# A change to a kernel

A Trainium2 kernel in raw Bass. Each change is traced through the code before it is run; then its result is given, and at the end why.

## The kernel

This version passes the check below. Parts that the changes do not touch are left out, as marked.

~~~python
from contextlib import ExitStack
import concourse.bass as bass
from concourse import mybir
F32 = mybir.dt.float32
F16 = mybir.dt.float16
BF16 = mybir.dt.bfloat16
I16 = mybir.dt.int16
I32 = mybir.dt.int32
ALU = mybir.AluOpType
ACT = mybir.ActivationFunctionType
AX = mybir.AxisListType
P = 128
EPS = 1e-05
SLOPE = 0.2
BIG = 1e30
TINY = 1e-30
NORMAL = 1024.0
class Link:
    def __init__(self, eng, sem):
        self.eng, self.sem, self.base, self.k = eng, sem, 0, 0
    def loop(self, i, per):
        self.start, self.per = self.base + self.k, per
        self.base = self.start + i * per
        self.k = 0
    def end_loop(self, n):
        assert self.k == self.per, (self.k, self.per)
        self.base, self.k = self.start + n * self.per, 0
    def settle(self):
        self.eng.wait_ge(self.sem, self.base + self.k)
    def __call__(self, ins, wait=True):
        ins.then_inc(self.sem, 1)
        self.k += 1
        if wait:
            self.eng.wait_ge(self.sem, self.base + self.k)
def build(nc, x, src, dst, typ, wf, wb, wloop, bf, bb, bself, w1, att_src, att_dst, b1, out):
    N, D = x.shape
    H, F_HEAD = att_src.shape
    R = wf.shape[0]
    E = src.shape[0]
    NB = -(-N // P)
    HALF = 8
    STEP = 2 * HALF
    ET = -(-E // (P * STEP)) * STEP
    ITS = ET // STEP
    EC = ET + STEP
    STEPS = 2 * ITS + 2
    TG = -(-ET // P)
    T = -(-(E // P + NB) // 16) * 16
    TH = T // 2
    TQ = T // 16
    IT2 = T // 16
    ARENA = 85120 // 4
    WREG = max(R * 2 * D, NB * D, 2 * T * H)
    SB = 7
    assert NB % SB == 0
    OB = 8
    OG = (NB - 1) // OB
    FULL = E // P
    REST = E - FULL * P
    with ExitStack() as ctx:
        def sb(name, shape, dt):
            return ctx.enter_context(nc.sbuf_tensor(name, shape, dt))
        def sem(name):
            return ctx.enter_context(nc.semaphore(name))
        bank = [ctx.enter_context(nc.psum_tensor(f"bank{i}", [P, 512], F32)) for i in range(8)]
# ... lines 66 to 75 left out
        def carve(at, shape, dt):
# ... lines 77 to 80 left out
            words = -(-n * size // 4)
            assert at % 4 == 0 and at // 4 + words <= ARENA, (at, words)
            v = arena[:, at // 4:at // 4 + words]
            if dt != F32:
# ... lines 85 to 129 left out
        def seen_of(h, u):
            return seen[:, h, :].rearrange("p (b t) -> p b t", t=HALF)[:, :, u]
# ... lines 132 to 140 left out
        pen, at1 = carve(at1, [TQ * P], BF16)
        lastT, at1 = carve(at1, [TQ * P], F16)
        assert at1 <= 4 * NB * (D + H) + 4 * 16 * D
        wreg = sb("wreg", [P, WREG], F32)
        x_all = wreg[:, 0:NB * D].rearrange("p (b d) -> p b d", d=D)
        wrel = wreg[:, 0:R * 2 * D].rearrange("p (r c o) -> p r c o", c=2, o=D)
        asrc = wreg[:, 0:T * H]
        smax = wreg[:, T * H:2 * T * H]
        asrc3 = asrc.rearrange("p (t h) -> p t h", h=H)
        smax3 = smax.rearrange("p (t h) -> p t h", h=H)
        sidx = [sb(f"sidx{s}", [P, T], I32) for s in range(2)]
        sloc = [sb(f"sloc{s}", [P, T], F16) for s in range(2)]
        sblk = [sb(f"sblk{s}", [P, T], I16) for s in range(2)]
        deg = [sb(f"deg{s}", [P, NB], F32) for s in range(2)]
        inv = [sb(f"inv{s}", [P, NB], F32) for s in range(2)]
        has = [sb(f"has{s}", [P, NB], F32) for s in range(2)]
        stats = sb("stats", [P, SB, 6], F32)
        mvs = sb("mvs", [P, SB, 2], F32)
        mv = sb("mv", [P, NB, 2], F32)
        rstd = sb("rstd", [P, NB], F32)
        mv2 = mv[:, :, :].rearrange("p b j -> p (b j)")
        eps = sb("eps", [P, 1], F32)
        minus1 = sb("minus1", [P, 1], F32)
        xin = sb("xin", [P, D], F32)
        xh = sb("xh", [P, D], F32)
        hT = sb("hT", [P, 2, P], F32)
        stage = sb("stage", [P, 2, 4 * D], F32)
        wl = sb("wl", [P, 2, D], F32)
        bias_rows = sb("bias_rows", [P, 4, D], F32)
        w1x = sb("w1x", [P, 2, D + 2 * H], F32)
        grow = sb("grow", [P, D + 2 * H], F32)
        asn = sb("asn", [P, NB, H], F32)
        tab = sb("tab", [P, NB, 2 * H], F32)
        tab2 = tab[:, :, :].rearrange("p b j -> p (b j)")
        macc = sb("macc", [P, NB * H], F32)
        gm = sb("gm", [P, 1], F32)
        gmd = sb("gmd", [P, H], F32)
        att_rows = sb("att_rows", [P, 2, D], F32)
        selfst = sb("selfst", [P, D], F32)
        gsel8 = sb("gsel8", [P, P], F32)
        gmin_part = sb("gmin_part", [P, 1], F32)
        gmin_row = sb("gmin_row", [P, H], F32)
        idxst = sb("idxst", [P, 2, HALF], I32)
        ast = sb("ast", [P, 16, H], F32)
        score = sb("score", [P, 16, H], F32)
        rden = sb("rden", [P, NB, H], F32)
        stg = sb("stg", [P, 2, P], F32)
        def scratch(name, shape):
            return nc.dram_tensor(name, shape, F32, kind="Internal").ap()
        xpad = scratch("xpad", (NB * P, D))
        xself = scratch("xself", (NB * P, D))
        hTd = scratch("hTd", (NB * P, 2 * P))
        table = [scratch(f"table{s}", (NB * P * R, D)) for s in range(2)]
        x1d = scratch("x1d", (NB * P, D))
        gtab = scratch("gtab", (NB * P, D))
        stab = scratch("stab", (NB * P, H))
        consts = sem("consts")
        pads_set = sem("pads_set")
        loaded = sem("loaded")
        nat_ready = sem("nat_ready")
        col_psum = sem("col_psum")
        col_taken = sem("col_taken")
        dv = sem("dv")
        a_oh = sem("a_oh")
        a_used = sem("a_used")
        a_done = sem("a_done")
        b_cnt = sem("b_cnt")
        b_tot = sem("b_tot")
        s_oh = sem("s_oh")
        s_tr = sem("s_tr")
        s_trcopied = sem("s_trcopied")
        s_c = sem("s_c")
        s_h = sem("s_h")
        s_g = sem("s_g")
        s_eq = sem("s_eq")
        s_rk = sem("s_rk")
        s_pos = sem("s_pos")
        p_oh = sem("p_oh")
        p_used = sem("p_used")
        p_done = sem("p_done")
        p_taken = sem("p_taken")
        x_all_in = sem("x_all_in")
        x_all_zero = sem("x_all_zero")
        x_stored = sem("x_stored")
        w_in = sem("w_in")
        wb_in = sem("wb_in")
        stats_read = sem("stats_read")
        var_ready = sem("var_ready")
        std_ready = sem("std_ready")
        xin_in = sem("xin_in")
        xin_used = sem("xin_used")
        xh_ready = sem("xh_ready")
        xT_psum = sem("xT_psum")
        hT_ready = sem("hT_ready")
        hT_out = sem("hT_out")
        hT_in = sem("hT_in")
        hT_again = sem("hT_again")
        loop_psum = sem("loop_psum")
        self_ready = sem("self_ready")
        self_out = sem("self_out")
        rel_psum = sem("rel_psum")
        rel_copied = sem("rel_copied")
        tend_ready = sem("tend_ready")
        tend_psum = sem("tend_psum")
        tend_cmp = sem("tend_cmp")
        blk_psum = sem("blk_psum")
        blk_taken = sem("blk_taken")
        s_read = sem("s_read")
        s_rank = sem("s_rank")
        acc_in = sem("acc_in")
        idx_copied = sem("idx_copied")
        rows_free = sem("rows_free")
        oh_ready = sem("oh_ready")
        agg_done = sem("agg_done")
        acc_free = sem("acc_free")
        x1_ready = sem("x1_ready")
        x1_out = sem("x1_out")
        n_xh = sem("n_xh")
        n_T = sem("n_T")
        n_hT = sem("n_hT")
        n_psum = sem("n_psum")
        n_grow = sem("n_grow")
        n_out = sem("n_out")
        n_used = sem("n_used")
        gm_T = sem("gm_T")
        gm_ready = sem("gm_ready")
        gm_mm = sem("gm_mm")
        asrc_all = sem("asrc_all")
        f_stage = sem("f_stage")
        f_T = sem("f_T")
        f_copied = sem("f_copied")
        b_stage = sem("b_stage")
        b_T = sem("b_T")
        b_copied = sem("b_copied")
        m_max = sem("m_max")
        m_psum = sem("m_psum")
        tab_ready = sem("tab_ready")
        l_T = sem("l_T")
        l_ohT = sem("l_ohT")
        l_look = sem("l_look")
        l_sc = sem("l_sc")
        l_exp = sem("l_exp")
        x1_in = sem("x1_in")
        fin = sem("fin")
        out_done = sem("out_done")
        pace = sem("pace")
        idx_ready = sem("idx_ready")
        w_all = sem("w_all")
        msg_ready = sem("msg_ready")
        fin_start = sem("fin_start")
        gathered = [sem(f"gathered{u}") for u in range(16)]
        stage_sem = [[sem(f"table_out{s}_{j}") for j in range(2)] for s in range(2)]
        NG = TG * 3
        def load_blocks(engine, s, t):
            return nc.values_load_multi_w_load_instructions(
                sblk[s][0:1, bass.ds(t, HALF)], engines=[engine], min_val=0, max_val=NB - 1,
                skip_runtime_bounds_check_because="made from at most NB - 1 comparisons")[1]
        block = ctx.enter_context(nc.Block())
        @block.sync
        def _(sp):
            sp.wait_ge(pads_set, 1)
            g = FULL // P
            for j, a in enumerate((dst, src, typ)):
                sp.dma_start(nat[:, j, 0:g, :], a[0:g * P * P].rearrange("(g t p) -> t g p", t=P, p=P)).then_inc(loaded, 16)
                sp.dma_start(nat[0:FULL - g * P, j, g, :], a[g * P * P:FULL * P].rearrange("(t p) -> t p", p=P)).then_inc(loaded, 16)
                sp.dma_start(nat[FULL - g * P:FULL - g * P + 1, j, g, 0:REST], a[FULL * P:E].rearrange("(t p) -> t p", t=1)).then_inc(loaded, 16)
            sp.wait_ge(x_all_zero, 1)
            full_rows = (NB - 1) * P
            sp.dma_start(x_all[:, 0:NB - 1, :], x[0:full_rows, :].rearrange("(b p) d -> p b d", p=P)).then_inc(x_all_in, 16)
            sp.dma_start(x_all[0:N - full_rows, NB - 1, :], x[full_rows:N, :]).then_inc(x_all_in, 16)
            sp.dma_start(wl[:, :, :], wloop.rearrange("(c i) o -> i c o", i=P)).then_inc(w_all, 16)
            sp.dma_start(w1x[:, :, 0:D], w1.rearrange("(c i) o -> i c o", i=P)).then_inc(w_all, 16)
            for j, b in enumerate((bself, bf, bb, b1)):
                sp.dma_start(bias_rows[:, j, :], b.partition_broadcast(P)).then_inc(w_all, 16)
            for j, b in enumerate((att_src, att_dst)):
                sp.dma_start(att_rows[:, j, :], b.rearrange("h f -> (h f)").partition_broadcast(P)).then_inc(w_all, 16)
            sp.wait_ge(x_all_in, 32)
            sp.dma_start(xpad.rearrange("(b p) d -> p b d", p=P), x_all[:, :, :]).then_inc(x_stored, 16)
            sp.wait_ge(x_stored, 16)
            sp.wait_ge(stats_read, NB)
            sp.dma_start(wrel, wf.rearrange("r (c i) o -> i r c o", i=P)).then_inc(w_in, 16)
            def table_rows(s, it):
                rows_of = table[s].rearrange("(n r) d -> n (r d)", r=R)
                for j in range(4):
                    sp.wait_ge(rel_copied, 8 * (s * NB + it) + 2 * (j + 1))
                    sp.dma_start(rows_of[bass.ds(it * P, P), j * 4 * D:(j + 1) * 4 * D], stage[:, j % 2, :]).then_inc(stage_sem[s][j % 2], 16)
            def load_x(it):
                sp.wait_ge(xin_used, it + 1)
                sp.dma_start(xin[:, :], xpad[bass.ds(it * P, P), :]).then_inc(xin_in, 16)
            def store_block(it, last):
                sp.wait_ge(hT_ready, it + 1)
                sp.dma_start(hTd[bass.ds(it * P, P), :], hT[:, :, :].rearrange("p c n -> p (c n)")).then_inc(hT_out, 16)
                if not last:
                    load_x(it + 1)
                sp.wait_ge(self_ready, it + 1)
                sp.dma_start(xself[bass.ds(it * P, P), :], selfst[:, :]).then_inc(self_out, 16)
                table_rows(0, it)
            load_x(0)
            with sp.Fori(0, NB - 1) as it:
                store_block(it, False)
            store_block(NB - 1, True)
            sp.wait_ge(rel_psum, 8 * NB)
            sp.dma_start(wrel, wb.rearrange("r (c i) o -> i r c o", i=P)).then_inc(wb_in, 16)
            sp.wait_ge(hT_out, 16 * (NB + 1))
            sp.wait_ge(p_taken, 2)
            sp.wait_ge(self_out, 16 * (NB + 1))
            sp.dma_start(acc0.rearrange("p (b d) -> p b d", d=D), xself.rearrange("(b p) d -> p b d", p=P)).then_inc(acc_in, 16)
            def load_hT(it):
                sp.wait_ge(hT_again, it + 1)
                sp.dma_start(xin[:, :], hTd[bass.ds(it * P, P), :]).then_inc(hT_in, 16)
            load_hT(0)
            with sp.Fori(0, NB - 1) as it:
                load_hT(it + 1)
                table_rows(1, it)
            table_rows(1, NB - 1)
            sp.wait_ge(x1_ready, 1)
            sp.dma_start(x1d.rearrange("(b p) d -> p b d", p=P), acc0.rearrange("p (b d) -> p b d", d=D)).then_inc(x1_out, 16)
            with sp.Fori(0, NB) as it:
                sp.wait_ge(n_grow, it + 1)
                sp.dma_start(gtab[bass.ds(it * P, P), :], grow[:, 0:D]).then_inc(n_out, 16)
                sp.dma_start(stab[bass.ds(it * P, P), :], grow[:, D:D + H]).then_inc(n_out, 16)
            sp.wait_ge(fin_start, 1)
            sp.wait_ge(x1_out, 16)
            sp.dma_start(x_all[:, :, :], x1d.rearrange("(b p) d -> p b d", p=P)).then_inc(x1_in, 16)
            for g in range(OG):
                sp.wait_ge(fin, g + 1)
                sp.dma_start(out[g * OB * P:(g + 1) * OB * P, :].rearrange("(b p) d -> p b d", p=P), x_all[:, g * OB:(g + 1) * OB, :]).then_inc(out_done, 16)
            sp.wait_ge(fin, OG + 1)
            sp.dma_start(out[full_rows:N, :], x_all[0:N - full_rows, NB - 1, :]).then_inc(out_done, 16)
            sp.wait_ge(out_done, 16 * (OG + 1))
        @block.gpsimd
        def _(pool):
            link = Link(pool, consts)
            pool.iota(iota_row[:, :], pattern=[[1, T]], base=0, channel_multiplier=0, allow_small_or_imprecise_dtypes=True).then_inc(consts, 1)
            pool.iota(iota_part[:, :], pattern=[[0, 1]], base=0, channel_multiplier=1, allow_small_or_imprecise_dtypes=True).then_inc(consts, 1)
            link.base = 2
            link(pool.memset(ident16[:, :], 0.0))
            link(pool.affine_select(out=ident16[:, :], in_=ident16[:, :], compare_op=ALU.not_equal, fill=1.0, base=0, pattern=[[-1, P]], channel_multiplier=1))
            link(pool.memset(ident32[:, :], 0.0))
            link(pool.affine_select(out=ident32[:, :], in_=ident32[:, :], compare_op=ALU.not_equal, fill=1.0, base=0, pattern=[[-1, P]], channel_multiplier=1))
            link(pool.memset(before16[:, :], 0.0))
            link(pool.affine_select(out=before16[:, :], in_=before16[:, :], compare_op=ALU.is_gt, fill=-1.0, base=0, pattern=[[1, P]], channel_multiplier=-1))
            link(pool.memset(above32[:, :], 1.0))
            link(pool.affine_select(out=above32[:, :], in_=above32[:, :], compare_op=ALU.is_gt, fill=0.0, base=0, pattern=[[1, P]], channel_multiplier=-1))
            link(pool.memset(ones32[:, :], 1.0))
            link(pool.memset(zero16[:, :], 0.0))
            link(pool.memset(ones16[:, :], 1.0))
            link(pool.memset(oblkT[:, :, :], 0.0))
            def gather(k, from_table, to, idx, free):
                with pool.Fori(0, IT2) as it:
                    for h in range(2):
                        half = 2 * (k * IT2 + it) + h
                        pool.wait_ge(free, half + 1)
                        pool.sem_inc(pace, 1)
                        pool.tensor_copy(idxst[:, h, :], idx[:, bass.ds(it * 16 + h * HALF, HALF)]).then_inc(idx_copied, 1)
                        pool.wait_ge(idx_copied, half + 1)
                        pool.sem_inc(pace, 1)
                        for u in range(HALF):
                            pool.indirect_dma_start(to(h * HALF + u), None, from_table,
                                                    bass.IndirectOffsetOnAxis(idxst[:, h, u:u + 1], 0)).then_inc(gathered[h * HALF + u], 16)
            pool.wait_ge(p_taken, 2)
            for s in range(2):
                for q in range(2):
                    pool.wait_ge(stage_sem[s][q], 16 * (2 * NB + 1))
                gather(s, table[s], lambda u: rows[:, u, 0:D], sidx[s], rows_free)
            pool.wait_ge(n_out, 32 * NB + 32)
            pool.wait_ge(idx_ready, 1)
            gather(2, stab, lambda u: ast[:, u, :], sidx[0], rows_free)
            pool.wait_ge(b_stage, TQ)
            gather(3, gtab, lambda u: rows[:, u, :], sidx[0], rows_free)
        NCONST = 14
        @block.scalar
        def _(act):
            for n in range(NG):
                act.wait_ge(col_psum, n + 1)
                nc.scalar.copy(col[:, n // TG, (n % TG) * P:(n % TG + 1) * P], bank[n % 2][:, 0:P]).then_inc(col_taken, 1)
            act.wait_ge(var_ready, 1)
            nc.scalar.activation(rstd[:, :], mv[:, :, 1], ACT.Sqrt, bias=eps[:, 0:1]).then_inc(std_ready, 1)
            act.wait_ge(consts, NCONST)
            act.sem_inc(hT_out, 16)
            for s in range(2):
                for q in range(2):
                    act.sem_inc(stage_sem[s][q], 16)
            def relation_rows(s, it, groups, b0):
                for g in groups:
                    n = 8 * (s * NB + it) + g
                    if g % 2 == 0:
                        act.wait_ge(stage_sem[s][g // 2 % 2], 16 * (2 * it + g // 4 + 1))
                        act.sem_inc(pace, 1)
                    act.wait_ge(rel_psum, n + 1)
                    nc.scalar.copy(stage[:, g // 2 % 2, (g % 2) * 2 * D:(g % 2 + 1) * 2 * D], bank[b0 + g % 2][:, :]).then_inc(rel_copied, 1)
            for s in range(2):
                def turned(n, h):
                    hs = slice(h * HALF, (h + 1) * HALF)
                    act.wait_ge(s_tr, s * (STEPS - 1) + n + 1)
                    nc.scalar.copy(olocT16[:, hs, :], bank[0][:, :].bitcast(F16).rearrange("p (t e) -> p t e", e=P)).then_inc(s_trcopied, 1)
                    nc.scalar.copy(oblkT[0:NB, hs, :], bank[1][0:NB, :].bitcast(F16).rearrange("p (t e) -> p t e", e=P)).then_inc(s_trcopied, 1)
                turned(0, 0)
                with act.Fori(0, ITS) as it:
                    for h in range(2):
                        n = 2 * it + h + 1
                        turned(n, (h + 1) % 2)
                        if h == 0 and s == 0:
                            act.wait_ge(hT_out, 16 * (it + 1))
                            act.wait_ge(xT_psum, it + 1)
                            nc.scalar.activation(hT[:, :, :], bank[6][:, 0:2 * P].rearrange("p (c n) -> p c n", n=P), ACT.Relu).then_inc(hT_ready, 1)
                        act.wait_ge(s_rank, s * 2 * ITS + n)
                        for c in range(2):
                            act.wait_ge(s_eq, 2 * (s * 2 * ITS + n) + c - 1)
                            nc.scalar.activation(equal[:, 4 * c:4 * c + 4, :], bank[4 + c][:, :].rearrange("p (t e) -> p t e", e=P), ACT.Relu,
                                                 bias=minus1[:, 0:1]).then_inc(s_rk, 1)
                        if s == 0:
                            relation_rows(0, it, range(4 * h, 4 * h + 4), 6)
            act.sem_inc(hT_again, 1)
            with act.Fori(0, NB) as it:
                act.wait_ge(hT_in, 16 * (it + 1))
                act.wait_ge(rel_psum, 8 * (NB + it))
                nc.scalar.copy(hT[:, :, :].rearrange("p c n -> p (c n)"), xin[:, :]).then_inc(hT_again, 1)
                relation_rows(1, it, range(8), 0)
            act.wait_ge(var_ready, 2)
            nc.scalar.activation(rstd[:, :], mv[:, :, 1], ACT.Sqrt, bias=eps[:, 0:1]).then_inc(std_ready, 1)
            act.sem_inc(n_out, 32)
            with act.Fori(0, NB) as it:
                act.wait_ge(n_T, it + 1)
                nc.scalar.activation(hT[:, :, :], bank[0][:, 0:2 * P].rearrange("p (c n) -> p c n", n=P), ACT.Relu).then_inc(n_hT, 1)
                act.wait_ge(n_out, 32 * (it + 1))
                act.sem_inc(pace, 1)
                act.wait_ge(n_psum, it + 1)
                nc.scalar.copy(grow[:, :], bank[1][:, 0:D + 2 * H]).then_inc(n_grow, 1)
            with act.Fori(0, IT2) as it:
                for h in range(2):
                    for u in range(h * HALF, (h + 1) * HALF):
                        act.wait_ge(gathered[u], 16 * (2 * IT2 + it + 1))
                    act.sem_inc(pace, 1)
                    nc.scalar.copy(asrc[:, bass.ds(it * 16 * H + h * HALF * H, HALF * H)],
                                   ast[:, h * HALF:(h + 1) * HALF, :].rearrange("p t h -> p (t h)")).then_inc(asrc_all, 1)
                    act.wait_ge(asrc_all, 2 * it + h + 1)
                    act.sem_inc(rows_free, 1)
            act.wait_ge(gm_ready, 1)
            with act.Fori(0, TQ) as q:
                act.wait_ge(f_T, q + 1)
                act.sem_inc(pace, 1)
                nc.scalar.activation(segmax[:, bass.ds(q * P, P)], bank[0][:, 0:P], ACT.Identity, bias=gmin_part[:, 0:1]).then_inc(f_copied, 1)
                nc.scalar.copy(locT[:, bass.ds(q * P, P)], bank[0][:, P:2 * P]).then_inc(f_copied, 1)
            with act.Fori(0, TQ) as q:
                act.wait_ge(b_T, q + 1)
                act.sem_inc(pace, 1)
                nc.scalar.copy(smax.rearrange("p (k q h) -> p q k h", q=TQ, h=H)[:, bass.ds(q, 1), :, :],
                               bank[1][:, 0:P].rearrange("p (q k h) -> p q k h", q=1, h=H)).then_inc(b_copied, 1)
            with act.Fori(0, IT2) as it:
                for h in range(2):
                    for q in range(2):
                        act.wait_ge(l_T, 2 * (2 * it + h) + q + 1)
                        nc.scalar.copy(ohT[:, h * HALF + 4 * q:h * HALF + 4 * q + 4, :], bank[q][:, :].rearrange("p (t e) -> p t e", e=P)).then_inc(l_ohT, 1)
                    act.wait_ge(l_sc, 2 * it + h + 1)
                    w8 = score[:, h * HALF:(h + 1) * HALF, :]
                    nc.scalar.activation(w8, w8, ACT.Exp).then_inc(l_exp, 1)
        @block.tensor
        def _(pe):
            pe.wait_ge(consts, NCONST)
            pe.wait_ge(nat_ready, 1)
            for n in range(NG):
                if n >= 2:
                    pe.wait_ge(col_taken, n - 1)
                nc.tensor.transpose(bank[n % 2][:, 0:P], natf[:, n // TG, n % TG, :], ident32[:, :]).then_inc(col_psum, 1)
            pe.wait_ge(col_taken, NG)
            def relations(s, it, groups, b0):
                for g in groups:
                    n = 8 * (s * NB + it) + g
                    if g > 1 or s == 1:
                        pe.wait_ge(rel_copied, n - 1)
                    for c in range(2):
                        mm = nc.tensor.matmul(bank[b0 + g % 2][:, :], hT[:, c, :], wrel[:, 2 * g:2 * g + 2, c, :], start=(c == 0), stop=(c == 1))
                    mm.then_inc(rel_psum, 1)
            pe.sem_inc(a_used, 2)
            pe.sem_inc(p_used, 4)
            for s in range(2):
                if s:
                    pe.wait_ge(p_taken, s)
                nc.tensor.matmul(bank[6][:, 0:NB], zero16[:, 0:P], zero16[:, 0:NB], start=True, stop=False)
                with pe.Fori(0, ITS) as it:
                    for h in range(2):
                        step = 2 * (s * ITS + it) + h
                        pe.wait_ge(a_oh, (HALF + 1) * (step + 1))
                        for u in range(h * HALF, h * HALF + HALF):
                            mm = nc.tensor.matmul(bank[6][:, 0:NB], oloc[:, u, :], oblk[:, u, :], start=False, stop=False)
                        mm.then_inc(a_used, 1)
                nc.tensor.matmul(bank[6][:, 0:NB], zero16[:, 0:P], zero16[:, 0:NB], start=False, stop=True).then_inc(a_done, 1)
                pe.wait_ge(b_cnt, s + 1)
                nc.tensor.matmul(bank[7][:, 0:NB], ones32[:, :], cnt[:, :], start=True, stop=True).then_inc(b_tot, 1)
                nc.tensor.matmul(bank[7][:, 64:64 + NB], above32[:, :], cnt[:, :], start=True, stop=True).then_inc(b_tot, 1)
                pe.wait_ge(tend_ready, s + 1)
                nc.tensor.transpose(bank[4][0:NB, 0:P], tend[:, :], ident32[:, :]).then_inc(tend_psum, 1)
                pe.wait_ge(tend_cmp, s + 1)
                for c in range(2):
                    mm = nc.tensor.matmul(bank[4 + c][:, 0:TH], ones16[0:NB - 1, :], blkT[0:NB - 1, c * TH:(c + 1) * TH], start=True, stop=True)
                mm.then_inc(blk_psum, 1)
                pe.wait_ge(blk_taken, 2 * (s + 1))
                def turn(n, h):
                    hs = [h * HALF + u for u in range(HALF)]
                    pe.wait_ge(s_oh, (HALF + 1) * (s * STEPS + n + 1) - 1)
                    t16 = bank[0][:, :].bitcast(F16).rearrange("p (t e) -> p t e", e=P)
                    b16 = bank[1][:, :].bitcast(F16).rearrange("p (t e) -> p t e", e=P)
                    for u in range(HALF):
                        nc.tensor.transpose(t16[:, u, :], oloc[:, hs[u], :], ident16[:, :])
                    pe.wait_ge(s_oh, (HALF + 1) * (s * STEPS + n + 1))
                    pe.sem_inc(pace, 1)
                    for u in range(HALF):
                        mm = nc.tensor.transpose(b16[0:NB, u, :], oblk[:, hs[u], :], ident16[:, :])
                    mm.then_inc(s_tr, 1)
                    for u in range(HALF):
                        counts = bank[2][:, 0:NB * HALF].rearrange("p (b t) -> p b t", t=HALF)[:, :, u]
                        mm = nc.tensor.matmul(counts, oloc[:, hs[u], :], oblk[:, hs[u], :], start=True, stop=True)
                    mm.then_inc(s_c, 1)
                turn(0, 0)
                if s == 0:
                    pe.wait_ge(w_in, 16)
                    pe.wait_ge(w_all, 16 * 8)
                    pe.sem_inc(s_rank, 1)
                    pe.sem_inc(s_rk, 2)
                    pe.sem_inc(s_read, 1)
                with pe.Fori(0, ITS) as it:
                    for h in range(2):
                        n = 2 * it + h + 1
                        last = s * 2 * ITS + n
                        pe.wait_ge(s_trcopied, 2 * (s * (STEPS - 1) + n))
                        pe.wait_ge(s_h, s * (STEPS - 1) + n)
                        turn(n, (h + 1) % 2)
                        if h == 0 and s == 0:
                            pe.wait_ge(xh_ready, it + 1)
                            for c in range(2):
                                mm = nc.tensor.transpose(bank[6][:, c * P:(c + 1) * P], xh[:, c * P:(c + 1) * P], ident32[:, :])
                            mm.then_inc(xT_psum, 1)
                        pe.wait_ge(s_rk, 2 * (last - 1) + 2)
                        for u in range(HALF):
                            o = bank[4 + u // 4][:, (u % 4) * P:(u % 4 + 1) * P]
                            q = h * HALF + u
                            nc.tensor.matmul(o, olocT16[:, q, :], olocT16[:, q, :], start=True, stop=False)
                            nc.tensor.matmul(o, oblkT[:, q, :], oblkT[:, q, :], start=False, stop=False)
                            mm = nc.tensor.matmul(o, ident16[:, :], before16[:, :], start=False, stop=True)
                            if u % 4 == 3:
                                mm.then_inc(s_eq, 1)
                        pe.wait_ge(s_read, last)
                        for u in range(HALF):
                            q = h * HALF + u
                            o = bank[3][:, u * NB:(u + 1) * NB]
                            parts = [place16[:, 2 * h + 1, :], place16[:, 2 * h + 1, :], place16[:, 2 * h, :]]
                            if u:
                                parts.append(seen_of(h, u - 1))
                            for j, part in enumerate(parts):
                                nc.tensor.matmul(o, olocT16[:, q, :], part, start=j == 0, stop=j == len(parts) - 1)
                        pe.wait_ge(s_rk, 2 * last + 2)
                        for u in range(HALF):
                            c = HALF * NB + u
                            mm = nc.tensor.matmul(bank[3][:, c:c + 1], equal[:, u, :], ones16[:, 0:1], start=True, stop=True)
                        mm.then_inc(s_g, 1)
                        pe.sem_inc(s_rank, 1)
                        if h == 0 and s == 0:
                            pe.wait_ge(hT_ready, it + 1)
                            for c in range(2):
                                mm = nc.tensor.matmul(bank[7][:, 0:D], hT[:, c, :], wl[:, c, :], start=(c == 0), stop=(c == 1))
                            mm.then_inc(loop_psum, 1)
                            pe.wait_ge(self_ready, it + 1)
                        if s == 0:
                            relations(0, it, range(4 * h, 4 * h + 4), 6)
                            if h == 1:
                                pe.wait_ge(rel_copied, 8 * (it + 1))
                pe.wait_ge(s_pos, s + 1)
                pe.wait_ge(s_trcopied, 2 * (s + 1) * (STEPS - 1))
                for c in range(2):
                    for k in range(2):
                        nc.tensor.matmul(bank[2 * k + c][:, 0:TH], zero16[:, 0:P], zero16[:, 0:TH], start=True, stop=False)
                with pe.Fori(0, ET // 4) as it:
                    for u in range(4):
                        pe.wait_ge(p_oh, 3 * (4 * (s * (ET // 4) + it) + u + 1))
                        for k in range(2):
                            for c in range(2):
                                mm = nc.tensor.matmul(bank[2 * k + c][:, 0:TH], olo[:, u, k, :], ohi[:, u, c * TH:(c + 1) * TH], start=False, stop=False)
                        mm.then_inc(p_used, 1)
                for c in range(2):
                    for k in range(2):
                        mm = nc.tensor.matmul(bank[2 * k + c][:, 0:TH], zero16[:, 0:P], zero16[:, 0:TH], start=False, stop=True)
                mm.then_inc(p_done, 1)
            def sum_tiles(k, it, nodes):
                for h in range(2):
                    half = 2 * (k * IT2 + it) + h
                    for u in range(h * HALF, (h + 1) * HALF):
                        pe.wait_ge(oh_ready, HALF * half + u % HALF + 1)
                        pe.wait_ge(gathered[u], 16 * (k * IT2 + it + 1))
                        pe.wait_ge(acc_free, 16 * (k * IT2 + it) + u + 1)
                        nc.tensor.matmul(bank[4 + u % 4][:, 0:D], oh[:, u, :], rows[:, u, 0:D], start=True, stop=True).then_inc(agg_done, 1)
                        if nodes and u % 2:
                            relations(1, it, [u // 2], 0)
                    pe.wait_ge(agg_done, 16 * (k * IT2 + it) + (h + 1) * HALF)
                    pe.sem_inc(rows_free, 1)
            pe.wait_ge(wb_in, 16)
            with pe.Fori(0, NB) as it:
                pe.wait_ge(hT_again, it + 2)
                sum_tiles(0, it, True)
            with pe.Fori(NB, IT2) as it:
                sum_tiles(0, it, False)
            with pe.Fori(0, IT2) as it:
                sum_tiles(1, it, False)
            def turn_node(it):
                pe.wait_ge(n_xh, it + 1)
                for c in range(2):
                    mm = nc.tensor.transpose(bank[0][:, c * P:(c + 1) * P], xh[:, c * P:(c + 1) * P], ident32[:, :])
                mm.then_inc(n_T, 1)
            def node_row(it, last):
                pe.wait_ge(n_hT, it + 1)
                if not last:
                    turn_node(it + 1)
                pe.wait_ge(n_used, it + 1)
                for c in range(2):
                    mm = nc.tensor.matmul(bank[1][:, 0:D + 2 * H], hT[:, c, :], w1x[:, c, :], start=(c == 0), stop=(c == 1))
                mm.then_inc(n_psum, 1)
            turn_node(0)
            with pe.Fori(0, NB - 1) as it:
                node_row(it, False)
            node_row(NB - 1, True)
            pe.wait_ge(gm_T, 1)
            nc.tensor.transpose(bank[2][0:H, 0:P], gmd[:, :], ident32[:, :]).then_inc(gm_mm, 1)
            pe.wait_ge(gm_T, 2)
            nc.tensor.matmul(bank[3][:, 0:1], gsel8[0:H, :], gm[0:H, :], start=True, stop=True).then_inc(gm_mm, 1)
            nc.tensor.matmul(bank[4][:, 0:H], ones32[0:H, :], gmd[0:H, :], start=True, stop=True).then_inc(gm_mm, 1)
            with pe.Fori(0, TQ) as q:
                pe.wait_ge(f_stage, q + 1)
                for j in range(2):
                    mm = nc.tensor.transpose(bank[0][:, j * P:(j + 1) * P], stg[:, j, :], ident32[:, :])
                mm.then_inc(f_T, 1)
            with pe.Fori(0, TQ) as q:
                pe.wait_ge(b_stage, q + 1)
                nc.tensor.transpose(bank[1][:, 0:P], stg[:, 0, :], ident32[:, :]).then_inc(b_T, 1)
            with pe.Fori(0, IT2 // 2) as it:
                for j in range(4):
                    g = 4 * it + j
                    pe.wait_ge(oh_ready, 16 * 2 * IT2 + HALF * (g + 1))
                    for u in range(HALF):
                        mm = nc.tensor.matmul(bank[2 + j][:, u * H:(u + 1) * H], four[j][:, u, :],
                                              smax[:, bass.ds((g * HALF + u) * H, H)], start=True, stop=True)
                    mm.then_inc(m_psum, 1)
            pe.wait_ge(tab_ready, 1)
            def turn_one_hots(it, h, q):
                pe.wait_ge(oh_ready, 16 * (3 * IT2 + it) + HALF * h + 4 * (q + 1))
                for u in range(4):
                    mm = nc.tensor.transpose(bank[q][:, u * P:(u + 1) * P], oh[:, h * HALF + 4 * q + u, :], ident32[:, :])
                mm.then_inc(l_T, 1)
            def look_up(it, h, blks):
                pe.wait_ge(l_ohT, 2 * (2 * it + h) + 2)
                for u in range(HALF):
                    mm = nc.tensor.matmul(bank[2 + h][:, u * 2 * H:(u + 1) * 2 * H], ohT[:, h * HALF + u, :],
                                          tab2[:, bass.ds(blks[u] * 2 * H, 2 * H)], start=True, stop=True)
                mm.then_inc(l_look, 1)
            def sum_messages(it, last):
                for h in range(2):
                    ahead = not (last and h)
                    if ahead:
                        blks = load_blocks(mybir.EngineType.PE, 0, (it + h) * 16 + (1 - h) * HALF)
                    for j in range(HALF):
                        u = h * HALF + j
                        pe.wait_ge(msg_ready, 16 * it + u + 1)
                        pe.wait_ge(acc_free, 16 * (2 * IT2 + it) + u + 1)
                        nc.tensor.matmul(bank[4 + u % 4][:, 0:D], oh[:, u, :], rows[:, u, 0:D], start=True, stop=True)
                        nc.tensor.matmul(bank[4 + u % 4][:, D:D + H], oh[:, u, :], score[:, u, :], start=True, stop=True).then_inc(agg_done, 1)
                        if ahead and j in (1, 2):
                            turn_one_hots(it + h, 1 - h, j - 1)
                        if ahead and j == 4:
                            look_up(it + h, 1 - h, blks)
                    pe.wait_ge(agg_done, 16 * (2 * IT2 + it) + (h + 1) * HALF)
# ... lines 710 to 718 left out
        def _(dve):
            V = nc.vector
# ... lines 721 to 755 left out
            for s in range(2):
# ... lines 757 to 774 left out
                def local_one_hots(t, h, done, first=0, end=HALF):
                    for u in range(first, end):
                        V.tensor_scalar(oloc[:, h * HALF + u, :], iota_row[:, 0:P], keyloc[:, bass.ds(t + u, 1)], None, ALU.is_equal).then_inc(done, 1)
                def block_one_hots(t, h, done):
                    kb = keyblk[:, bass.ds(t, HALF)].unsqueeze(2).to_broadcast([P, HALF, NB])
                    ib = iota_row[:, 0:NB].unsqueeze(1).to_broadcast([P, HALF, NB])
                    V.tensor_tensor(oblk[:, h * HALF:(h + 1) * HALF, :], ib, kb, ALU.is_equal).then_inc(done, 1)
# ... lines 782 to 804 left out
                def split_places(n, h, t, sem):
                    link(V.tensor_scalar(place_i[:, 0, :], place, 1023, None, ALU.bitwise_and), wait=False)
                    link(V.tensor_scalar(place_i[:, 1, :], place, 10, None, ALU.arith_shift_right), wait=False)
                    local_one_hots(t, 1 - h, sem, 0, 4)
                    link.settle()
                    link(V.tensor_copy(place16[:, 2 * h, :], place_i[:, 0, :]), wait=False)
                    link(V.tensor_scalar(place16[:, 2 * h + 1, :], place_i[:, 1, :], 512.0, None, ALU.mult), wait=False)
                    local_one_hots(t, 1 - h, sem, 4, HALF)
                def count_on(n, h):
                    dve.wait_ge(s_c, s * (STEPS - 1) + n + 1)
                    link(V.tensor_tensor_scan(seen[:, h, :], later, bank[2][:, 0:HALF * NB], 0.0, ALU.mult, ALU.add))
                    link(V.tensor_tensor(place, place, seen_of(h, HALF - 1), ALU.add))
                    dve.sem_inc(s_h, 1)
# ... lines 818 to 824 left out
                with dve.Fori(0, ITS) as it:
# ... lines 826 to 829 left out
                    for h in range(2):
# ... lines 831 to 838 left out
                        dve.sem_inc(s_read, 1)
                        if h == 0 and s == 0:
                            dve.wait_ge(self_out, 16 * (it + 1))
                            link(V.tensor_tensor(selfst[:, :], xin[:, :], bias_rows[:, 0, :], ALU.add))
                            dve.sem_inc(xin_used, 1)
                            dve.wait_ge(loop_psum, it + 1)
                            V.scalar_tensor_tensor(selfst[:, :], bank[7][:, 0:D], 2.0, selfst[:, :], ALU.mult, ALU.add).then_inc(self_ready, 1)
                link.end_loop(ITS)
# ... lines 847 to 880 left out
            def one_hots_ready(s, it, h, first=0, end=HALF):
                for u in range(h * HALF + first, h * HALF + end):
                    V.tensor_scalar(oh[:, u, :], iota_row[:, 0:P], sloc[s][:, bass.ds(it * 16 + u, 1)], None, ALU.is_equal).then_inc(oh_ready, 1)
            def blocks_of(s, t):
                return load_blocks(mybir.EngineType.DVE, s, t)
# ... lines 886 to 913 left out
            def normalised(b):
                V.tensor_scalar(xh[:, :], acc0[:, bass.ds(b * D, D)], mv2[:, bass.ds(2 * b, 1)], rstd[:, bass.ds(b, 1)], ALU.subtract, ALU.mult).then_inc(n_xh, 1)
            def take_attention_terms(b, last):
                if not last:
                    dve.wait_ge(n_T, b + 1)
                    dve.sem_inc(pace, 1)
                    normalised(b + 1)
                dve.wait_ge(n_grow, b + 1)
                V.tensor_copy(asn[:, bass.ds(b, 1), :], grow[:, D:D + H].unsqueeze(1)).then_inc(dv, 1)
                V.tensor_copy(tab[:, bass.ds(b, 1), 0:H], grow[:, D + H:D + 2 * H].unsqueeze(1)).then_inc(dv, 1)
                dve.wait_ge(dv, link.base + link.k + 2 * b + 2)
                dve.sem_inc(n_used, 1)
# ... lines 926 to 971 left out
            def group_one_hots(g, slot, first=0, end=HALF):
                for u in range(first, end):
                    V.tensor_scalar(four[slot][:, u, :], iota_row[:, 0:P], sloc[0][:, bass.ds(g * HALF + u, 1)], None, ALU.is_equal).then_inc(oh_ready, 1)
            def tile_maxima(it, last):
                for j in range(4):
                    g = 4 * it + j
                    ahead = not (last and j >= 2)
                    blks = blocks_of(0, g * HALF)
                    dve.wait_ge(m_psum, g + 1)
                    for u in range(HALF):
                        m = macc[:, bass.ds(blks[u] * H, H)]
                        V.tensor_tensor(m, m, bank[2 + j][:, u * H:(u + 1) * H], ALU.max).then_inc(m_max, 1)
                        if ahead:
                            group_one_hots(g + 2, (j + 2) % 4, u, u + 1)
                        dve.wait_ge(m_max, HALF * g + u + 1)
# ... lines 987 to 997 left out
            def scores(it, h):
                w8 = score[:, h * HALF:(h + 1) * HALF, :]
                look = bank[2 + h][:, 0:HALF * 2 * H].rearrange("p (t j) -> p t j", j=2 * H)
                dve.wait_ge(l_look, 2 * it + h + 1)
                link(V.tensor_tensor(w8, look[:, :, 0:H], asrc3[:, bass.ds(it * 16 + h * HALF, HALF), :], ALU.add))
                link(V.scalar_tensor_tensor(w8, w8, SLOPE, w8, ALU.mult, ALU.max))
                link(V.tensor_tensor(w8, w8, look[:, :, H:2 * H], ALU.subtract))
                link(V.tensor_scalar(w8, w8, 0.0, None, ALU.min))
                dve.sem_inc(l_sc, 1)
            def message(it, u):
                dve.wait_ge(gathered[u], 16 * (3 * IT2 + it + 1))
                r = rows[:, u, 0:D].rearrange("p (h f) -> p h f", h=H)
                V.tensor_tensor(r, r, score[:, u, :].unsqueeze(2).to_broadcast([P, H, F_HEAD]), ALU.mult).then_inc(msg_ready, 1)
            def add(it, u, blk):
                a = accf[:, bass.ds(blk * (D + H), D + H)]
                tg = 16 * (2 * IT2 + it) + u
                dve.wait_ge(agg_done, tg + 1)
                dve.wait_ge(acc_free, 4 + tg)
                V.tensor_tensor(a, a, bank[4 + u % 4][:, 0:D + H], ALU.add).then_inc(acc_free, 1)
            def attend(it, last):
                for h in range(2):
                    ahead = not (last and h)
                    blks = blocks_of(0, it * 16 + h * HALF)
                    for j in range(HALF):
                        if j >= 2:
                            message(it, h * HALF + j)
                        if ahead and j < 3:
                            one_hots_ready(0, it + h, 1 - h, 3 * j, min(3 * j + 3, HALF))
                        if j >= 3:
# ... lines 1027 to 1036 left out
            def first_message(it, h):
                dve.wait_ge(l_exp, 2 * it + h + 1)
                dve.sem_inc(pace, 1)
                message(it, h * HALF)
# ... lines 1041 to 1063 left out
def kernel(**inputs):
# ... lines 1065 to 1069 left out
    def given(name):
        a = np.ascontiguousarray(inputs[name])
        arrays["in_" + name] = a
        return nc.dram_tensor("in_" + name, a.shape, mybir.dt.from_np(a.dtype), kind="ExternalInput").ap()
# ... lines 1074 to 1076 left out
    out = nc.dram_tensor("out", inputs["x"].shape, F32, kind="ExternalOutput").ap()
# ... lines 1078 to 1080 left out
~~~

## The check

Each version is built for the chip and then run in the instruction-level simulator with its race detector on. The run must end, and the outputs must be finite and agree with the reference within bounds. A version can fail by a data race, a semaphore race, a deadlock, NaN or inf, wrong values, a read of memory that it has not written, or a refusal by the build. The simulator fills memory that was never written with NaN and refuses most reads of bytes that still belong to an earlier tile. The race detector takes semaphore waits and drains, with what follows from them, as order. Queue order serves between TensorE's matmuls and transposes, except in the row-tile case below; on another engine it does not order a compute instruction's write after an earlier compute instruction's read, whatever the distance. It also counts as data races, when nothing orders them, two engines on one PSUM bank and 32-partition quadrant, reads included; two matmuls from different row tiles of one tiling mode into one bank and quadrant; and two Pool instructions in which different Q7 cores both read or both write the same 16 partitions, the cores being counted from each operand's start partition. A wait on an engine's compute instruction covers its earlier compute instructions. Most reads of SBUF or PSUM bytes last written under another tensor's name are refused, padding included.

## Change 1, to the kernel above

~~~diff
--- before.py
+++ after.py
@@ -240,6 +240,7 @@
         self_out = sem("self_out")
         rel_psum = sem("rel_psum")
         rel_copied = sem("rel_copied")
+        rel_round = sem("rel_round")
         tend_ready = sem("tend_ready")
         tend_psum = sem("tend_psum")
         tend_cmp = sem("tend_cmp")
@@ -418,6 +419,7 @@
             nc.scalar.activation(rstd[:, :], mv[:, :, 1], ACT.Sqrt, bias=eps[:, 0:1]).then_inc(std_ready, 1)
             act.wait_ge(consts, NCONST)
             act.sem_inc(hT_out, 16)
+            act.sem_inc(rel_round, 1)
             for s in range(2):
                 for q in range(2):
                     act.sem_inc(stage_sem[s][q], 16)
@@ -451,6 +453,9 @@
                                                  bias=minus1[:, 0:1]).then_inc(s_rk, 1)
                         if s == 0:
                             relation_rows(0, it, range(4 * h, 4 * h + 4), 6)
+                            if h == 1:
+                                act.wait_ge(rel_copied, 8 * (it + 1))
+                                act.sem_inc(rel_round, 1)
             act.sem_inc(hT_again, 1)
             with act.Fori(0, NB) as it:
                 act.wait_ge(hT_in, 16 * (it + 1))
@@ -567,6 +572,7 @@
                         pe.wait_ge(s_h, s * (STEPS - 1) + n)
                         turn(n, (h + 1) % 2)
                         if h == 0 and s == 0:
+                            pe.wait_ge(rel_round, it + 1)
                             pe.wait_ge(xh_ready, it + 1)
                             for c in range(2):
                                 mm = nc.tensor.transpose(bank[6][:, c * P:(c + 1) * P], xh[:, c * P:(c + 1) * P], ident32[:, :])
@@ -595,16 +601,18 @@
                             mm = nc.tensor.matmul(bank[3][:, c:c + 1], equal[:, u, :], ones16[:, 0:1], start=True, stop=True)
                         mm.then_inc(s_g, 1)
                         pe.sem_inc(s_rank, 1)
-                        if h == 0 and s == 0:
-                            pe.wait_ge(hT_ready, it + 1)
-                            for c in range(2):
-                                mm = nc.tensor.matmul(bank[7][:, 0:D], hT[:, c, :], wl[:, c, :], start=(c == 0), stop=(c == 1))
-                            mm.then_inc(loop_psum, 1)
-                            pe.wait_ge(self_ready, it + 1)
                         if s == 0:
-                            relations(0, it, range(4 * h, 4 * h + 4), 6)
-                            if h == 1:
-                                pe.wait_ge(rel_copied, 8 * (it + 1))
+                            if h == 0:
+                                pe.wait_ge(hT_ready, it + 1)
+                                for c in range(2):
+                                    mm = nc.tensor.matmul(bank[7][:, 0:D], hT[:, c, :], wl[:, c, :], start=(c == 0), stop=(c == 1))
+                                mm.then_inc(loop_psum, 1)
+                            relations(0, it, [4 * h], 6)
+                            if h == 0:
+                                pe.wait_ge(self_ready, it + 1)
+                            relations(0, it, range(4 * h + 1, 4 * h + 4), 6)
+                if s == 0:
+                    pe.wait_ge(rel_copied, 8 * NB)
                 pe.wait_ge(s_pos, s + 1)
                 pe.wait_ge(s_trcopied, 2 * (s + 1) * (STEPS - 1))
                 for c in range(2):
~~~

### Trace

1. The diff, hunk by hunk.
- Hunk 1 adds the semaphore `rel_round`.
- Hunk 2: ACT adds 1 to `rel_round` before its `s` loop.
- Hunk 3: ACT, at `s == 0`, `h == 1`, waits `rel_copied >= 8 * (it + 1)` and then adds 1 to `rel_round`.
- Hunk 4: PE, at `h == 0`, `s == 0`, waits `rel_round >= it + 1` before the `xh` transposes into bank 6.
- Hunk 5: PE issues relation group 0 (bank 6) before the wait on `self_ready`. Groups 1 to 3 follow that wait. Groups 4 to 7 stay at `h == 1`. The end-of-trip wait `rel_copied >= 8 * (it + 1)` leaves the loop, and one `rel_copied >= 8 * NB` follows it.

2. Values of `rel_round`. Only ACT increments it: 1 at the start, then 1 per trip of the `s == 0` loop.
- PE trip 0 needs 1, met by the initial increment.
- Trip 1 needs 2, which comes only after ACT passed `rel_copied >= 8`.
- Trip 7 needs 8, after `rel_copied >= 56`.
- The last trip, `ITS - 1`, needs `ITS`; the final value is `ITS + 1`.
Nothing clears it, and each value is produced in one place. The loop runs `ITS` trips while SP and `xh` work in `NB` blocks. The unchanged waits (`hT_ready`, `self_ready`) already pair these one to one, so `ITS` equals `NB` and `8 * NB` is the whole count of `s == 0`.

3. Does the `rel_round` increment truly mean that the copies are complete? The Trainium skill on PSUM warns that an increment on a sequencer-only instruction is no completion signal. Here `act.sem_inc(rel_round, 1)` follows `act.wait_ge(rel_copied, 8 * (it + 1))`, and `rel_copied` is attached to each `nc.scalar.copy(stage[...])`. The eighth copy of trip `it` brings it to `8 * it + 8`. The sequencer therefore reaches the increment only after completion. The warning is answered by that wait.

4. Bank 6 over trips. In trip 0 PE transposes `xh` into bank 6, ACT reads it with the Relu (`hT_ready` 1), and PE waits `hT_ready >= 1`. It then issues the bank 7 loop matmul and group 0 into bank 6. The only bank 6 reader since the transposes is that Relu, so group 0 is ordered without `self_ready`. Group 2 waits `rel_copied >= 1`, group 4 `>= 3`, group 6 `>= 5`. Each covers the previous reader of bank 6 (groups 0, 2 and 4 copied). In trip 1 the transposes overwrite group 6, whose copy gives count 7, and `rel_round >= 2` implies 8. Trip 7 works the same way with 55 and 56. Bank 6 is closed.

5. Bank 7 over trips. The loop matmul in trip 1 overwrites group 7 of trip 0, whose copy gives count 8. No direct wait on `rel_copied` stands in front of it in the `h == 0` tail. PE has, however, already passed `rel_round >= 2` earlier in the same trip. DVE then reads `bank[7][:, 0:D]` in `scalar_tensor_tensor` with `self_ready`. Could group 0 running meanwhile collide? It writes bank 6, not 7. Group 1 writes bank 7, and since `g > 1` is false it has no `rel_copied` wait. But `pe.wait_ge(self_ready, it + 1)` comes before `range(4 * h + 1, 4 * h + 4)`. Group 3 waits `>= 8 * it + 2`, group 5 `+ 4`, group 7 `+ 6`, each the previous bank 7 copy. For `h == 1`, `[4]` then `range(5, 8)` covers groups 4 to 7 once each. All eight groups are issued, in the old order.

6. What did the removed wait order besides banks 6 and 7? PE can now enter trip `it + 1` while ACT still copies groups 6 and 7. The newly early work is `turn(n, 1)` only, since the new wait stands right behind it.
- `turn` writes bank 0 and bank 1. Their ACT readers are covered by `s_trcopied >= 2 * n`.
- It writes bank 2, whose DVE reader is covered by `s_h >= n`. That increment stands after `link(...)`, which waits for the scan.
- It reads `oloc` and `oblk`, gated by `s_oh`.
No buffer here is one that relation copies touch: they read banks 6 and 7 and write `stage`.

7. Does an earlier `s_c` let DVE overwrite something PE still reads? `count_on` writes `seen[:, h, :]`. PE's rank matmuls reading `seen_of(h, u - 1)` in the preceding half are earlier on PE than the `turn` matmul that carries `s_c`. The Trainium skill states that matmuls complete in program order, so `s_c` covers those reads. Some DVE lines around this (818 to 838) are left out. Relation copies share only banks and `stage` with ACT, so the printed lines give DVE no reason to have used the old wait. In the loop `equal` is reused behind `s_eq` and bank 3 behind `s_read`, as before.

8. `hT` and `wrel`. The Relu of trip 1 rewrites `hT` after `xT_psum >= 2`. That transpose is later on PE than every relation matmul of trip 0, so their reads are complete. The SP store of `hT` is covered by `hT_out`. SP replaces `wrel` after `rel_psum >= 8 * NB`, raised by the matmuls themselves and untouched.

9. Is there a cycle? At trip `it`, PE's wait needs ACT through `relation_rows` of trip `it - 1`, `h == 1`. ACT there needs `s_tr`, `s_rank` and `s_eq` of that half, `rel_psum` up to `8 * it`, and `stage_sem` from SP. PE issued all of its share before leaving trip `it - 1`. SP's `table_rows` needs `rel_copied`, and its `self_ready` and `hT_ready` for trip `it - 1` are already raised. Its `load_x(it)` needs `xin_used`, given by DVE at trip `it - 1` before `loop_psum` is even waited on. ACT asks for `s_tr` of the new trip only after its `rel_round` increment. The self-wait on `rel_copied` concerns copies already issued. Group 0 placed ahead of `self_ready` needs only `hT` and `wrel`. No cycle.

10. Leaving `s == 0`. The last groups 6 and 7 may still be in copy when the loop ends; `pe.wait_ge(rel_copied, 8 * NB)` follows. At `s == 1` the zeroing matmul on bank 6 and the `ones32` matmul on bank 7 come after it. The placement matmuls use banks 0 to 3, with `s_pos` and `s_trcopied` kept. Later `relations(1, ...)` waits `rel_copied >= n - 1` as before. Closed.

11. Build side. Two register-valued waits in a row before a transpose resemble `oh_ready`, `gathered`, `acc_free` in `sum_tiles`. One more semaphore leaves the total below the 256 on the core, of which some are reserved. No tensor or operand is new. What `pace` serves is not shown. A wait followed by `sem_inc` on ACT already occurs with `asrc_all` and `rows_free`.

12. Weighing. No fault was found. The riskiest new access is the loop matmul into bank 7 at trip `it + 1`, against ACT's copy of group 7. It is closed by `pe.wait_ge(rel_round, it + 1)` with ACT's `act.wait_ge(rel_copied, 8 * (it + 1))` behind it. The forecast is a pass.

Verdict before the run: it passes the check (chance of passing: 92 in 100).

### Result

The version passed the check.

## Why change 1 passed

A near version failed with a data race:

~~~text
PsumBankConflict: PSUM bank conflict (core 0): PE WRITE(bank6) and the earlier Activation READ(bank6) both use PSUM bank 6, partitions 0-31, and nothing orders them: the earlier instruction is Activation instruction #856 and engine PE is only synchronized with Activation instructions through #855.
Prior Instruction I-791 : ACT TensorCopy wait:S[rel_psum]>=R[Activation_tmp_788] out=[dt.float32@stage_set+1024:[[2048, 128], [1, 512]]] in=[dt.float32@bank6_set:[[512, 128], [1, 512]]]  update:S[rel_copied]++1
[cut]
~~~

From that version to this one:

~~~diff
--- before.py
+++ after.py
@@ -612,4 +612,6 @@
                                 pe.wait_ge(self_ready, it + 1)
                             relations(0, it, range(4 * h + 1, 4 * h + 4), 6)
+                if s == 0:
+                    pe.wait_ge(rel_copied, 8 * NB)
                 pe.wait_ge(s_pos, s + 1)
                 pe.wait_ge(s_trcopied, 2 * (s + 1) * (STEPS - 1))
~~~

The easiest place to break was the exit of the `s == 0` loop. The change removes the wait `rel_copied >= 8 * (it + 1)` that closed every trip. Inside the loop its work passes to `pe.wait_ge(rel_round, it + 1)`, but that wait guards only a following trip. After the last trip nothing in the loop makes PE wait for ACT's last relation copies, and at `s == 1` PE writes bank 6 with the zeroing matmul. The line that keeps this right is `pe.wait_ge(rel_copied, 8 * NB)` after the loop.

The near version differs by exactly that wait. Its message names a PE write of bank 6 against ACT's earlier `TensorCopy` out of bank 6 into `stage`, which updates `rel_copied`, with PE synchronized only through #855 and the read being #856. The PE instruction is cut from the message. It is likely the `zero16` matmul at the start of `s == 1`, the first bank 6 write after the loop, and the read likely the copy of group 6 in the last trip. The deciding rule is in the check's text and on the PSUM page: two engines on one bank and quadrant must be ordered, reads included.

Within the loop, ACT raises `rel_round` only after its own wait on `rel_copied`, so each increment stands for completed copies.

On a chip. No chip run of this version is shown, and a pass in the simulator leaves that open.

The trace in hindsight. Step 10 decided it: the last copies may be pending when the loop ends, and `8 * NB` follows before the bank 6 write of `s == 1`. Step 3 settles the increment on a sequencer instruction by the wait in front of it. Step 12 named the bank 7 reuse by the next trip's loop matmul as riskiest; that is closed as described, while the near version's run shows the exit exposure. Step 2 inferred `ITS` equal to `NB` from the pairing of waits, since the sizes are not printed. Step 7 leaned partly on left-out DVE lines. The pass settles both doubts for the checker.

To carry over. When a wait at the end of every loop trip is replaced by one at the head of the next trip, check the last trip separately: the writes to PSUM banks by the code after the loop must still be ordered after the last reader's completion, by a wait already passed or by one added after the loop, or by what else the checker takes as order.
